# A change to a kernel

A Trainium2 kernel in raw Bass. Each change is traced through the code before it is run; then its result is given, and at the end why.

## The inputs

From the reference program:

~~~python
kernel_name = 'mk_seq_postln_d1_jaxref_r4_6ea101'
~~~

The reference program's inputs, by name, type and shape:

~~~text
L0_attn_u: float32 [1, 4096, 512]
L0_attn_W_in: float32 [512, 2320]
L0_attn_conv_w: float32 [4, 1280]
L0_attn_conv_b: float32 [1280]
L0_attn_dt_bias: float32 [16]
L0_attn_A_log: float32 [16]
L0_attn_D: float32 [16]
L0_attn_norm_scale: float32 [1024]
L0_attn_W_out: float32 [1024, 512]
L0_ffn_W_up: float32 [2048, 512]
L0_ffn_b_up: float32 [2048]
L0_ffn_W_down: float32 [256, 2048]
L0_ffn_b_down: float32 [256]
L0_ffn_W_q: float32 [1024, 256]
L0_ffn_keys: float32 [8, 64, 2, 64]
L0_ffn_down_embed: float32 [4096, 256]
L0_ffn_up_embed: float32 [4096, 512]
~~~

## The kernel

This version passes the check below. Parts that the changes do not touch are left out, as marked.

~~~python
from contextlib import ExitStack
import numpy as np
import concourse.bass as bass
from concourse import mybir
F32 = mybir.dt.float32
U32 = mybir.dt.uint32
ALU = mybir.AluOpType
ACT = mybir.ActivationFunctionType
AX = mybir.AxisListType
P = 128
T = 4096
D = 512
DI = 1024
NS = 128
NH = 16
HD = 64
TAPS = 4
CONV = DI + 2 * NS
DPROJ = 2 * DI + 2 * NS + NH
DC = 2048
DP = 256
EH = 8
TOP = 8
NK = 64
HALF = 64
NE = NK * NK
ROW = DP + D
NT = T // P
KD = D // P
KC = CONV // P
KX = DI // P
PARTS = 3
KU = DC // P
KP = DP // P
RING = 13
PICKS = EH * TOP
NG = 2 * EH
DTB = 8
EPS = 1e-5
BANK = 512
DIAGS = 4
GROUPS = ("DDD", "PPP", "DDD", "DDD", "PDD", "PP", "PDDD", "PDD", "DD", "PPD", "DDDD", "PDDD", "PPDD", "DD", "PDD", "PD", "PPPP", "P", "DDD", "PDD", "PPPD", "D")
NEW = 4
NGRP = len(GROUPS)
FIRST = [sum(len(x) for x in GROUPS[:g]) for g in range(NGRP + 1)]
KINDS = "".join(GROUPS)
PE_ROWS = [k for k in range(PICKS) if KINDS[k] == "P"]
DVE_ROWS = [k for k in range(PICKS) if KINDS[k] == "D"]
PE_GRPS = [g for g in range(NGRP) if "P" in GROUPS[g]]
NPG = len(PE_GRPS)
assert FIRST[NGRP] == PICKS and FIRST[NEW] < RING
def signal_of(k):
    return PE_GRPS.index(max(g for g in PE_GRPS if FIRST[g] <= k)) + 1
def rows_of(g, kind):
    return [k for k in range(FIRST[g], FIRST[g + 1]) if KINDS[k] == kind]
def build(nc, uT, u, W_in, W_out, W_upT, W_downT, W_q, keysT, embed, consts, iota8, conv_w, conv_b,
          dt_bias, A_log, D_cols, norm_cols, b_up, b_down, out):
    with ExitStack() as ctx:
        def sb(name, shape, dt=F32):
            return ctx.enter_context(nc.sbuf_tensor(name, shape, dt))
        def sem(name):
            return ctx.enter_context(nc.semaphore(name))
        w_in = sb("w_in", [P, KD, DPROJ])
# ... lines 64 to 66 left out
        w_key = sb("w_key", [P, KP, NG * NK])
        cst = sb("cst", [P, 4, P])
        ident, later, upto, ones = (cst[:, n, :] for n in range(4))
# ... lines 70 to 78 left out
        steps = sb("steps", [P, NT, NH])
        epsc = sb("epsc", [P, 1])
        ring = sb("ring", [P, RING, ROW])
        ut = sb("ut", [P, D])
# ... lines 83 to 93 left out
        x1 = sb("x1", [P, D])
# ... lines 95 to 106 left out
        acc = sb("acc", [P, 2, D])
# ... lines 108 to 110 left out
        diag_c = sb("diag_c", [P, DIAGS, P])
# ... lines 112 to 127 left out
        bank = [ctx.enter_context(nc.psum_tensor(f"bank{n}", [P, BANK], F32)) for n in range(8)]
        Z_BANKS, SEG_BANKS, XT_BANKS, MISC, YOFF_BANKS = (0, 2), (4, 1, 0, 2), (4, 1), 0, (2, 0)
        Y_BANKS, ST_BANKS, YT_BANKS, OP, XBC_BANKS = (6, 7), (4, 1), (2, 0), 6, (7, 2, 0)
        X1T, UP_BANKS, DOWN, HT, SIM_BANKS, SUM = 6, (4, 1, 7, 2), 6, 6, (7, 6), 5
        running = bank[3]
        stage = ring[:, :, :].rearrange("p a b -> p (a b)")
        WQ_END = NG * DP + NG * NK
        wq_stage = stage[0:HALF, 0:NG * DP].rearrange("p (g c) -> p g c", g=NG)
        key_stage = stage[0:HALF, NG * DP:WQ_END].rearrange("p (g c) -> p g c", g=NG)
        u_stage = [stage[:, a:a + DTB * D].rearrange("p (t k c) -> p t k c", t=DTB, k=KD) for a in (WQ_END, 0)]
        w_small, wdt_in = sem("w_small"), sem("wdt_in")
        w_in_in, w_out_in, w_up_in, w_down_in, wq_in = (
            sem(n) for n in ("w_in_in", "w_out_in", "w_up_in", "w_down_in", "wq_in"))
        ublk_in, ut_in, utok_in = [sem("ublk_in0"), sem("ublk_in1")], sem("ut_in"), sem("utok_in")
        row_in = [sem(f"row_in{n}") for n in range(RING)]
        out_done = sem("out_done")
        zeroed, const_made, expa_made = sem("zeroed"), sem("const_made"), sem("expa_made")
        keyw_mm, keyw_out = sem("keyw_mm"), sem("keyw_out")
        dt_mm, dt_raw, dt_act, dt_dve = sem("dt_mm"), sem("dt_raw"), sem("dt_act"), sem("dt_dve")
        xbc_mm, z_mm, seg_mm, xT_mm, cb_mm, yoff_mm, y_mm, st_mm = (
            sem(n) for n in ("xbc_mm", "z_mm", "seg_mm", "xT_mm", "cb_mm", "yoff_mm", "y_mm", "st_mm"))
        yT_mm, op_mm, x1T_mm, h1_mm, hp_mm, hT_mm, sim_mm, row_pe = (
            sem(n) for n in ("yT_mm", "op_mm", "x1T_mm", "h1_mm", "hp_mm", "hT_mm", "sim_mm", "row_pe"))
        hist_ok, raw_ok, tap_ok, xc_ok, z_ok, am_ok, e_ok, dec_ok = (
            sem(n) for n in ("hist_ok", "raw_ok", "tap_ok", "xc_ok", "z_ok", "am_ok", "e_ok", "dec_ok"))
# ... lines 153 to 163 left out
        def _(sp):
            def load_u_block(b):
                sp.dma_start(u_stage[b % 2], uT[b * DTB:(b + 1) * DTB].rearrange("t p (k c) -> p t k c", k=KD))\
                    .then_inc(ublk_in[b % 2], 16)
            sp.dma_start(wq_stage, W_q.rearrange("(g n) c -> n g c", n=HALF)).then_inc(wq_in, 16)
            sp.dma_start(key_stage, keysT).then_inc(wq_in, 16)
            load_u_block(0)
            sp.wait_ge(keyw_mm, 4)
            load_u_block(1)
            for b in range(2, NT // DTB):
                sp.wait_ge(dt_mm, b - 1)
                load_u_block(b)
            sp.dma_start(ut[:, :], uT[0]).then_inc(ut_in, 16)
            sp.wait_ge(y_ok, 2)
            sp.dma_start(u_tok, u[0]).then_inc(utok_in, 16)
            def load_ut(i):
                sp.wait_ge(z_mm, 2 * i)
                sp.dma_start(ut[:, :], uT[bass.ds(i, 1)].rearrange("t p c -> p (t c)")).then_inc(ut_in, 16)
            def load_u(i):
                sp.wait_ge(y_ok, 2 * i + 2)
                sp.dma_start(u_tok, u[bass.ds(i, 1)].rearrange("t p c -> p (t c)")).then_inc(utok_in, 16)
            def store(t):
                sp.wait_ge(o_ok, t + 1)
                sp.dma_start(out[bass.ds(t, 1)].rearrange("t p c -> p (t c)"), obuf).then_inc(out_done, 16)
            load_ut(1)
            load_u(1)
            load_ut(2)
            for i in range(2, NT - 1):
                load_u(i)
                load_ut(i + 1)
                store(i - 2)
            load_u(NT - 1)
            store(NT - 3)
            store(NT - 2)
            store(NT - 1)
            sp.wait_ge(out_done, 16 * NT + 16)
        @block.gpsimd
        def _(pool):
            pool.memset(epsc[:, :], EPS).then_inc(zeroed, 1)
            pool.memset(smb[:, :], 0.0).then_inc(out_done, 16)
            pool.memset(state[:, :], 0.0).then_inc(zeroed, 1)
            pool.memset(raw[:, :, 0:TAPS - 1], 0.0).then_inc(zeroed, 1)
            def gathers(t, half, first):
                pool.wait_ge(idx_ok, t + 1)
                for k in range(PICKS):
                    j, of = (k - RING, t) if k >= RING else (max(range(k, PICKS, RING)), t - 1)
                    if k >= RING or not first:
                        if j in PE_ROWS:
                            pool.wait_ge(row_pe, NPG * of + signal_of(j))
                        else:
                            pool.wait_ge(row_used, len(DVE_ROWS) * of + DVE_ROWS.index(j) + 1)
                    pool.indirect_dma_start(
                        out=ring[:, k % RING, :], out_offset=None, in_=embed,
                        in_offset=bass.IndirectOffsetOnAxis(ap=idx[:, half, k:k + 1], axis=0))\
                        .then_inc(row_in[k % RING], 16)
            gathers(0, 0, True)
            for j in range(0, (NT - 2) // 2):
                gathers(2 * j + 1, 1, False)
                gathers(2 * j + 2, 0, False)
            gathers(NT - 1, 1, False)
        @block.tensor
        def _(pe):
            pe.wait_ge(wq_in, 32)
            for c in range(KP):
                for b in range(2):
                    for g in range(8):
                        gg = b * 8 + g
                        m = pe.matmul(bank[2 * c + b][:, g * NK:(g + 1) * NK], wq_stage[:, gg, c * P:(c + 1) * P],
                                      key_stage[:, gg, :], start=True, stop=True)
                    m.then_inc(keyw_mm, 1)
            pe.wait_ge(wdt_in, 16)
            for b in range(NT // DTB):
                pe.wait_ge(ublk_in[b % 2], 16 * (b // 2 + 1))
                for j in range(DTB):
                    for k in range(KD):
                        m = pe.matmul(bank[4 + b][:, j * NH:(j + 1) * NH], u_stage[b % 2][:, j, k, :],
                                      w_in[:, k, DPROJ - NH:DPROJ], start=(k == 0), stop=(k == KD - 1))
                m.then_inc(dt_mm, 1)
            pe.wait_ge(w_small, 160)
            pe.wait_ge(keyw_out, 4)
            pe.wait_ge(dt_raw, NT // DTB)
            pe.wait_ge(w_in_in, 16)
            def xbc_proj(i, first, part):
                if part == 0:
                    pe.wait_ge(ut_in, 16 * i + 16)
                    if not first:
                        pe.wait_ge(y_ok, 2 * i)
                if part == 1 and not first:
                    pe.wait_ge(yT_ok, 2 * i)
                for c in range(4 * part, min(4 * part + 4, KC)):
                    for k in range(KD):
                        m = pe.matmul(bank[XBC_BANKS[part]][:, (c % 4) * P:(c % 4 + 1) * P],
                                      w_in[:, k, DI + c * P:DI + (c + 1) * P], uT_v[:, k, :],
                                      start=(k == 0), stop=(k == KD - 1))
                m.then_inc(xbc_mm, 1)
            def z_proj(i, b):
                if b == 0:
                    pe.wait_ge(tap_ok, PARTS * (i + 1))
                for k in range(KD):
                    m = pe.matmul(bank[Z_BANKS[b]][:, :], uT_v[:, k, :], w_in[:, k, b * BANK:(b + 1) * BANK],
                                  start=(k == 0), stop=(k == KD - 1))
                m.then_inc(z_mm, 1)
            def step_sums(i, b):
                if b >= 2:
                    pe.wait_ge(z_ok, 2 * i + b - 1)
                pe.wait_ge(am_ok, 4 * i + b + 1)
                pe.matmul(bank[SEG_BANKS[b]][:, :], later, seg[:, 4 * b:4 * b + 4, :],
                          start=True, stop=True).then_inc(seg_mm, 1)
            def turn_x(i):
                pe.wait_ge(xc_ok, i + 1)
                for c in range(KX):
                    if c % 4 == 0:
                        pe.wait_ge(e_ok, 4 * i + 1 + c // 4)
                    m = pe.transpose(bank[XT_BANKS[c // 4]][:, (c % 4) * P:(c % 4 + 1) * P], xc[:, c, :], ident)
                    if c % 4 == 3:
                        m.then_inc(xT_mm, 1)
                pe.wait_ge(e_ok, 4 * i + 3)
                pe.transpose(bank[MISC][:, 0:P], xc[:, KX, :], ident)
                pe.matmul(bank[MISC][:, P:2 * P], xc[:, KX, :], xc[:, KX + 1, :], start=True, stop=True)
                pe.matmul(bank[MISC][:, 2 * P:2 * P + NH], upto, cur[:, 1, :], start=True, stop=True)
                pe.matmul(bank[MISC][:, 2 * P + NH:2 * P + 2 * NH], later, cur[:, 1, :], start=True, stop=True)
                pe.matmul(bank[MISC][:, 3 * P:3 * P + NH], ones, cur[:, 1, :], start=True, stop=True)\
                    .then_inc(cb_mm, 1)
            def y_off(i, first):
                if first:
                    pe.wait_ge(zeroed, 3)
                else:
                    pe.wait_ge(st_ok, 2 * i)
                pe.wait_ge(e_ok, 4 * i + 4)
                for b in range(2):
                    if b == 1:
                        pe.wait_ge(dec_ok, 4 * i + 4)
                    m = pe.matmul(bank[YOFF_BANKS[b]][:, :], xc[:, KX + 1, :], state[:, b * BANK:(b + 1) * BANK],
                                  start=True, stop=True)
                m.then_inc(yoff_mm, 1)
            def y_diag(i, first, b):
                if b == 0:
                    if first:
                        pe.wait_ge(const_made, KX)
                    else:
                        pe.wait_ge(found_ok, 2 * i)
                    pe.wait_ge(xdt_ok, 2 * i + 2)
                    pe.wait_ge(g_ok, i + 1)
                at = bank[Y_BANKS[b]]
                for c in range(4 * b, 4 * b + 4):
                    col = (c % 4) * P
                    pe.matmul(at[:, col:col + P], xc[:, c, :], diag_d[:, c, :], start=(c % 4 == 0), stop=False,
                              skip_group_check=True)
                    for hh in (2 * c, 2 * c + 1):
                        m = pe.matmul(at[:, col + hh % 2 * HD:col + hh % 2 * HD + HD], seg[:, hh, :],
                                      xdt[:, hh * HD:(hh + 1) * HD], start=False,
                                      stop=(c % 4 == 3 and hh % 2 == 1), skip_group_check=True)
                if b == 1:
                    m.then_inc(y_mm, 1)
            def state_in(i):
                pe.wait_ge(dec_ok, 4 * i + 4)
                for b in range(2):
                    pe.wait_ge(xdec_ok, 2 * i + b + 1)
                    pe.matmul(bank[ST_BANKS[b]][:, :], btok, xdec[:, b * BANK:(b + 1) * BANK],
                              start=True, stop=True).then_inc(st_mm, 1)
            def turn_y(i):
                pe.wait_ge(y_ok, 2 * i + 2)
                for c in range(KX):
                    m = pe.transpose(bank[YT_BANKS[c // 4]][:, (c % 4) * P:(c % 4 + 1) * P], y[:, c * P:(c + 1) * P],
                                     ident)
                    if c % 4 == 3:
                        m.then_inc(yT_mm, 1)
            def out_proj(i, first, b):
                if first and b == 0:
                    pe.wait_ge(const_made, 2 * KX)
                pe.wait_ge(yT_ok, 2 * i + b + 1)
                for c in range(4 * b, 4 * b + 4):
                    m = pe.matmul(bank[OP][:, :], yT[:, c * P:(c + 1) * P], w_out[:, c, :],
                                  start=(c == 0), stop=(c == KX - 1))
                if b == 1:
                    m.then_inc(op_mm, 1)
            def turn_x1(i):
                pe.wait_ge(x1_ok, i + 1)
                for k in range(KD):
                    m = pe.transpose(bank[X1T][:, k * P:(k + 1) * P], x1_new[:, k * P:(k + 1) * P], ident)
                m.then_inc(x1T_mm, 1)
# ... lines 345 to 368 left out
            def turn_h(i, ahead):
                pe.wait_ge(h_ok, i + 1)
                for c in range(KP):
                    m = pe.transpose(bank[HT][:, c * P:(c + 1) * P], h[:, c * P:(c + 1) * P], ident)
                m.then_inc(hT_mm, 1)
            def key_scores(i, b):
                if b == 0:
                    pe.wait_ge(hT_ok, i + 1)
                for c in range(KP):
                    m = pe.matmul(bank[SIM_BANKS[b]][:, :], hT[:, c, :], w_key[:, c, b * BANK:(b + 1) * BANK],
                                  start=(c == 0), stop=(c == KP - 1))
                m.then_inc(sim_mm, 1)
# ... lines 381 to 391 left out
                def old(*which):
                    for g in which:
                        if not first:
                            weighted(i - 1, g, False)
                def new(*which):
                    for g in which:
                        weighted(i, g, first)
# ... lines 399 to 450 left out
                new(1, 2, 3)
            xbc_proj(0, True, 0)
            xbc_proj(0, True, 1)
            xbc_proj(0, True, 2)
            z_proj(0, 0)
            z_proj(0, 1)
            for b in range(4):
                step_sums(0, b)
            turn_x(0)
            y_off(0, True)
            y_diag(0, True, 0)
            y_diag(0, True, 1)
            state_in(0)
            turn_y(0)
            out_proj(0, True, 0)
            out_proj(0, True, 1)
            tile(0, True, True)
            for i in range(1, NT - 1):
                tile(i, False, True)
            tile(NT - 1, False, False)
            for g in range(NEW, NGRP):
                weighted(NT - 1, g, False)
        @block.scalar
        def _(act):
            w_in_k = W_in.rearrange("(k p) n -> p k n", p=P)
            act.dma_start(w_in[:, :, DPROJ - NH:DPROJ], w_in_k[:, :, DPROJ - NH:DPROJ]).then_inc(wdt_in, 16)
            act.dma_start(small[:, 0, :], dt_bias).then_inc(w_small, 16)
            act.dma_start(small[:, 1, :], A_log).then_inc(w_small, 16)
# ... lines 479 to 481 left out
            act.dma_start(cbias[:, :], conv_b).then_inc(w_small, 16)
            act.dma_start(dcol[:, :], D_cols).then_inc(w_small, 16)
            act.dma_start(ncol[:, :], norm_cols).then_inc(w_small, 16)
            act.dma_start(bup[:, :], b_up).then_inc(w_small, 16)
            act.dma_start(bdown[:, :], b_down).then_inc(w_small, 16)
            act.dma_start(w_in[:, :, 0:DPROJ - NH], w_in_k[:, :, 0:DPROJ - NH]).then_inc(w_in_in, 16)
            act.wait_ge(dt_mm, NT // DTB)
            act.dma_start(w_out[:, :, :], W_out.rearrange("(k p) n -> p k n", p=P)).then_inc(w_out_in, 16)
            act.dma_start(w_up[:, :, :], W_upT.rearrange("(k p) n -> p k n", p=P)).then_inc(w_up_in, 16)
            act.dma_start(w_down[:, :, :], W_downT.rearrange("(k p) n -> p k n", p=P)).then_inc(w_down_in, 16)
            act.wait_ge(w_small, 160)
            act.activation(small[:, 2, :], small[:, 1, :], ACT.Exp).then_inc(expa_made, 1)
            act.wait_ge(dt_raw, NT // DTB)
            sp_e = acc[:, 0, :]
            act.activation(sp_e, steps[:, :, :].rearrange("p a b -> p (a b)"), ACT.Abs).then_inc(dt_act, 1)
            act.wait_ge(dt_act, 1)
            act.activation(sp_e, sp_e, ACT.Exp, scale=-1.0).then_inc(dt_act, 1)
            act.wait_ge(zeroed, 3)
            def coefs(t, g):
                for k in rows_of(g, "P"):
                    n = PE_ROWS.index(k)
                    act.wait_ge(zp_ok, NGRP * t + g + 1)
                    if len(PE_ROWS) * t + n >= DIAGS:
                        act.wait_ge(row_pe, NPG * (t - (n < DIAGS)) + signal_of(PE_ROWS[n - DIAGS]))
                    act.activation(diag_c[:, n % DIAGS, :], ident, ACT.Silu, scale=zp[:, k:k + 1]).then_inc(diag_ok, 1)
                mine = rows_of(g, "D")
                if mine:
                    act.wait_ge(zp_ok, NGRP * t + g + 1)
                    act.activation(coef[:, mine[0]:mine[-1] + 1], zp[:, mine[0]:mine[-1] + 1], ACT.Silu)\
                        .then_inc(coef_ok, 1)
            def history(i):
                act.wait_ge(conv_ok, PARTS * 3 * i)
                act.activation(raw[:, :, 0:TAPS - 1], raw[:, :, P:P + TAPS - 1], ACT.Copy).then_inc(hist_ok, 1)
                act.wait_ge(hist_ok, i)
                act.wait_ge(y_mm, i)
            def inputs(i, b):
                n = min(4, KC - 4 * b)
                at = bank[XBC_BANKS[b]]
                act.wait_ge(xbc_mm, 3 * i + b + 1)
                act.activation(raw[:, 4 * b:4 * b + n, TAPS - 1:],
                               at[:, 0:n * P].rearrange("p (a c) -> p a c", a=n), ACT.Copy).then_inc(raw_ok, 1)
                for c in range(4 * b, 4 * b + n):
                    m = act.activation(xc[:, c, :], at[:, (c % 4) * P:(c % 4 + 1) * P], ACT.Identity,
                                       bias=cbias[:, c:c + 1], scale=taps[:, c, TAPS - 1:TAPS])
                m.then_inc(tap_ok, 1)
            def conv_silu(i):
                act.wait_ge(conv_ok, PARTS * 3 * (i + 1))
                act.activation(xc[:, :, :], xc[:, :, :], ACT.Silu).then_inc(xc_ok, 1)
            def masked_steps(i, which, first):
                act.wait_ge(cur_ok, 2 * i + 2)
                if not first:
                    act.wait_ge(hp_mm, i)
                for hh in which:
                    m = act.activation(seg[:, hh, :], upto, ACT.Copy, scale=cur[:, 1, hh:hh + 1])
                    if hh % 4 == 3:
                        m.then_inc(am_ok, 1)
            def gates(i, first):
                for b in range(2):
                    act.wait_ge(z_mm, 2 * i + b + 1)
                    if b == 0 and not first:
                        act.wait_ge(sim_mm, 2 * i)
                    act.activation(zs[:, b * BANK:(b + 1) * BANK], bank[Z_BANKS[b]][:, :], ACT.Silu).then_inc(z_ok, 1)
            def decays(i, first):
                for b, at in enumerate(SEG_BANKS):
                    act.wait_ge(seg_mm, 4 * i + b + 1)
                    act.activation(seg[:, 4 * b:4 * b + 4, :],
                                   bank[at][:, :].rearrange("p (a c) -> p a c", a=4), ACT.Exp).then_inc(e_ok, 1)
                act.wait_ge(cb_mm, i + 1)
                act.activation(decay[:, 0, :], bank[MISC][:, 2 * P:2 * P + NH], ACT.Exp).then_inc(dec_ok, 1)
                act.activation(decay[:, 1, :], bank[MISC][:, 3 * P:3 * P + NH], ACT.Exp).then_inc(dec_ok, 1)
                act.activation(decay[:, 2, :], bank[MISC][:, 2 * P + NH:2 * P + 2 * NH], ACT.Exp).then_inc(dec_ok, 1)
                if not first:
                    act.wait_ge(st_mm, 2 * i)
                    act.wait_ge(g_ok, i)
                act.activation(bcb[:, :, :], bank[MISC][:, 0:2 * P].rearrange("p (a c) -> p a c", a=2), ACT.Copy)\
                    .then_inc(dec_ok, 1)
            def end_decay(i, which):
                act.wait_ge(xdt_ok, 2 * i + 2)
                act.wait_ge(dec_ok, 4 * i + 3)
                for hh in which:
                    m = act.activation(xdec[:, hh * HD:(hh + 1) * HD], xdt[:, hh * HD:(hh + 1) * HD], ACT.Copy,
                                       scale=decay[:, 2, hh:hh + 1])
                m.then_inc(xdec_ok, 1)
            def state_decay(i, which):
                act.wait_ge(yoff_mm, i + 1)
                act.wait_ge(dec_ok, 4 * i + 2)
                for hh in which:
                    m = act.activation(state[:, hh * HD:(hh + 1) * HD], state[:, hh * HD:(hh + 1) * HD], ACT.Copy,
                                       scale=decay[:, 1, hh:hh + 1])
                m.then_inc(dcy_ok, 1)
            def turn_y(i):
                for b in range(2):
                    act.wait_ge(yT_mm, 2 * i + b + 1)
                    if b == 0:
                        act.wait_ge(st_mm, 2 * i + 2)
                    act.activation(yT[:, b * BANK:(b + 1) * BANK], bank[YT_BANKS[b]][:, :], ACT.Identity).then_inc(yT_ok, 1)
            def gated_squares(i):
                act.wait_ge(yT_mm, 2 * i + 2)
                act.activation(y[:, :], y[:, :], ACT.Square, accum_out=sm[:, 0:1]).then_inc(sq_ok, 1)
            def gated_rms(i):
                act.wait_ge(sq_ok, i + 1)
                act.activation(sm[:, 1:2], sm[:, 0:1], ACT.Sqrt, scale=1.0 / DI, bias=epsc[:, :]).then_inc(rms_ok, 1)
            def deviation(i):
                act.wait_ge(bn_ok, 4 * i + 3)
                act.activation(sm[:, 3:4], mv[:, 1:2], ACT.Sqrt, bias=epsc[:, :]).then_inc(ln_ok, 1)
            def turn_x1(i):
                act.wait_ge(x1T_mm, i + 1)
                act.activation(x1T, bank[X1T][:, :].rearrange("p (a c) -> p a c", a=KD), ACT.Copy).then_inc(x1T_ok, 1)
            def up_silu(i, b):
                act.wait_ge(h1_mm, 4 * i + b + 1)
                for c in range(4 * b, 4 * b + 4):
                    m = act.activation(h1T[:, c, :], bank[UP_BANKS[b]][:, (c % 4) * P:(c % 4 + 1) * P], ACT.Silu,
                                       bias=bup[:, c:c + 1])
                m.then_inc(h1_ok, 1)
            def turn_h(i):
                act.wait_ge(hT_mm, i + 1)
                act.activation(hT, bank[HT][:, 0:DP].rearrange("p (a c) -> p a c", a=KP), ACT.Copy).then_inc(hT_ok, 1)
            def soft_exp(i):
                act.wait_ge(soft_ok, 4 * i + 1)
                act.activation(raised[:, :, :], raised[:, :, :], ACT.Exp).then_inc(exp_ok, 1)
            def back_sqrt(t):
                act.wait_ge(sum_ok, 3 * t + 3)
                act.activation(smb[:, 0:1], mvb[:, 1:2], ACT.Sqrt, bias=epsc[:, :]).then_inc(ln2_ok, 1)
            def hand_over(i, first):
                act.wait_ge(h_ok, i + 1)
                if not first:
                    act.wait_ge(dot_ok, NGRP * i)
                act.activation(hcur[:, :], h[:, :], ACT.Copy).then_inc(hcur_ok, 1)
            def save_x1(i, first):
                act.wait_ge(x1_ok, i + 1)
                if not first:
                    act.wait_ge(row_used, len(DVE_ROWS) * i - len(DVE_ROWS) + 1)
                act.activation(x1[:, :], x1_new, ACT.Copy).then_inc(saved_ok, 1)
            def tile(i, first, ahead):
                def old(*which):
                    for g in which:
                        if not first:
                            coefs(i - 1, g)
                def new(*which):
                    for g in which:
                        coefs(i, g)
# ... lines 623 to 675 left out
                new(3)
            for b in range(3):
                inputs(0, b)
            masked_steps(0, range(NH), True)
            conv_silu(0)
            gates(0, True)
            decays(0, True)
            for half in (range(NH // 2), range(NH // 2, NH)):
                end_decay(0, half)
                state_decay(0, half)
            turn_y(0)
            gated_squares(0)
            gated_rms(0)
            deviation(0)
            tile(0, True, True)
            for i in range(1, NT - 1):
                tile(i, False, True)
            tile(NT - 1, False, False)
            for g in range(NEW, NGRP):
                coefs(NT - 1, g)
            back_sqrt(NT - 1)
        @block.vector
        def _(dve):
            for c in range(2 * KP):
                dve.wait_ge(keyw_mm, c + 1)
                dve.tensor_copy(w_key[:, c // 2, (c % 2) * BANK:(c % 2 + 1) * BANK], bank[c][:, :]).then_inc(keyw_out, 1)
            dve.wait_ge(w_small, 160)
            for c in range(KX):
                dve.tensor_scalar(diag_d[:, c, :], ident, dcol[:, c:c + 1], None, ALU.mult).then_inc(const_made, 1)
            sp_x = steps[:, :, :].rearrange("p a b -> p (a b)")
            sp_e, sp_p, sp_r = acc[:, 0, :], acc[:, 1, :], x1[:, :]
            for b in range(NT // DTB):
                dve.wait_ge(dt_mm, b + 1)
                dve.tensor_tensor(steps[:, b * DTB:(b + 1) * DTB, :],
                                  bank[4 + b][:, 0:DTB * NH].rearrange("p (t n) -> p t n", n=NH),
                                  small[:, 0:1, :].to_broadcast([P, DTB, NH]), ALU.add).then_inc(dt_raw, 1)
            dve.wait_ge(dt_act, 2)
            dve.tensor_scalar(sp_r, sp_e, 2.0, None, ALU.add).then_inc(dt_dve, 1)
            dve.wait_ge(dt_dve, 1)
            dve.reciprocal(sp_r, sp_r).then_inc(dt_dve, 1)
            dve.wait_ge(dt_dve, 2)
            dve.tensor_tensor(sp_r, sp_e, sp_r, ALU.mult).then_inc(dt_dve, 1)
            dve.wait_ge(dt_dve, 3)
            dve.tensor_tensor(sp_e, sp_r, sp_r, ALU.mult).then_inc(dt_dve, 1)
            dve.wait_ge(dt_dve, 4)
            dve.tensor_scalar(sp_p, sp_e, 1.0 / 17, None, ALU.mult).then_inc(dt_dve, 1)
            for n, odd in enumerate((15, 13, 11, 9, 7, 5, 3)):
                dve.wait_ge(dt_dve, 5 + n)
                dve.scalar_tensor_tensor(out=sp_p, in0=sp_p, scalar=1.0 / odd, in1=sp_e, op0=ALU.add, op1=ALU.mult)\
                    .then_inc(dt_dve, 1)
            dve.wait_ge(dt_dve, 12)
            dve.scalar_tensor_tensor(out=sp_p, in0=sp_p, scalar=1.0, in1=sp_r, op0=ALU.add, op1=ALU.mult)\
                .then_inc(dt_dve, 1)
            dve.tensor_scalar(sp_x, sp_x, 0.0, 0.5, ALU.max, ALU.mult).then_inc(dt_dve, 1)
            dve.wait_ge(dt_dve, 14)
            dve.tensor_tensor(sp_p, sp_p, sp_x, ALU.add).then_inc(dt_dve, 1)
            dve.wait_ge(dt_dve, 15)
            dve.tensor_scalar(sp_x, sp_p, 2.0, None, ALU.mult).then_inc(dt_dve, 1)
            dve.wait_ge(dt_dve, 16)
            dve.wait_ge(expa_made, 1)
            dve.wait_ge(zeroed, 3)
            def heads(ap):
                return ap.rearrange("p (n c) -> p n c", c=HD)
            def time_steps(i):
                dt_i = steps[:, bass.ds(i, 1), :]
                dve.tensor_scalar(cur[:, 0:1, :], dt_i, 1.0, None, ALU.mult).then_inc(cur_ok, 1)
                dve.scalar_tensor_tensor(out=cur[:, 1:2, :], in0=dt_i, scalar=-1.0, in1=small[:, 2:3, :],
                                         op0=ALU.mult, op1=ALU.mult).then_inc(cur_ok, 1)
            def convolve(i, j, part):
                if j == 0:
                    dve.wait_ge(tap_ok, PARTS * i + part + 1)
                else:
                    dve.wait_ge(conv_ok, PARTS * (3 * i + j - 1) + part + 1)
                for c in range(4 * part, min(4 * part + 4, KC)):
                    m = dve.scalar_tensor_tensor(out=xc[:, c, :], in0=raw[:, c, j:j + P], scalar=taps[:, c, j:j + 1],
                                                 in1=xc[:, c, :], op0=ALU.mult, op1=ALU.add)
                m.then_inc(conv_ok, 1)
            def scaled_x(i):
                for b in range(2):
                    dve.wait_ge(xT_mm, 2 * i + b + 1)
                    dve.tensor_tensor(heads(xdt[:, b * BANK:(b + 1) * BANK]), heads(bank[XT_BANKS[b]][:, :]),
                                      cur[:, 0, 8 * b:8 * b + 8].unsqueeze(2).to_broadcast([P, 8, HD]),
                                      ALU.mult).then_inc(xdt_ok, 1)
            def masked_products(i):
                dve.wait_ge(dec_ok, 4 * i + 4)
                dve.tensor_tensor(cbm, cbm, upto, ALU.mult).then_inc(cbm_ok, 1)
                dve.wait_ge(e_ok, 4 * i + 4)
                dve.wait_ge(cbm_ok, i + 1)
                dve.tensor_tensor(seg[:, :, :], seg[:, :, :], cbm.unsqueeze(1).to_broadcast([P, NH, P]),
                                  ALU.mult).then_inc(g_ok, 1)
            def scan_out(i, b):
                dve.wait_ge(yoff_mm, i + 1)
                dve.wait_ge(xdec_ok, 2 * i + 2)
                dve.wait_ge(y_mm, i + 1)
                half = slice(b * BANK, (b + 1) * BANK)
                dve.tensor_tensor(heads(y[:, half]), heads(bank[YOFF_BANKS[b]][:, :]),
                                  decay[:, 0, 8 * b:8 * b + 8].unsqueeze(2).to_broadcast([P, 8, HD]),
                                  ALU.mult).then_inc(yoff_ok, 1)
            def scan_add(i, b):
                half = slice(b * BANK, (b + 1) * BANK)
                dve.wait_ge(yoff_ok, 2 * i + b + 1)
                dve.tensor_tensor(y[:, half], y[:, half], bank[Y_BANKS[b]][:, :], ALU.add).then_inc(y_half, 1)
            def scan_gate(i, b):
                half = slice(b * BANK, (b + 1) * BANK)
                dve.wait_ge(z_ok, 2 * i + 2)
                dve.wait_ge(y_half, 2 * i + b + 1)
                dve.tensor_tensor(y[:, half], y[:, half], zs[:, half], ALU.mult).then_inc(y_ok, 1)
            def new_state(i):
                dve.wait_ge(dcy_ok, 2 * i + 2)
                for b in range(2):
                    dve.wait_ge(st_mm, 2 * i + b + 1)
                    dve.tensor_tensor(state[:, b * BANK:(b + 1) * BANK], state[:, b * BANK:(b + 1) * BANK],
                                      bank[ST_BANKS[b]][:, :], ALU.add).then_inc(st_ok, 1)
            def residual(i):
                dve.wait_ge(rms_ok, i + 1)
                dve.reciprocal(sm[:, 2:3], sm[:, 1:2]).then_inc(rr_ok, 1)
                dve.wait_ge(rr_ok, i + 1)
                dve.wait_ge(op_mm, i + 1)
                dve.wait_ge(utok_in, 16 * i + 16)
                dve.scalar_tensor_tensor(out=x1_new, in0=bank[OP][:, :], scalar=sm[:, 2:3], in1=u_tok,
                                         op0=ALU.mult, op1=ALU.add).then_inc(bn_ok, 1)
                dve.wait_ge(bn_ok, 4 * i + 1)
                dve.bn_stats(st6[:, :], x1_new).then_inc(bn_ok, 1)
                dve.wait_ge(bn_ok, 4 * i + 2)
                dve.bn_aggr(mv[:, :], st6[:, :]).then_inc(bn_ok, 1)
            def norm1(i):
                dve.wait_ge(ln_ok, i + 1)
                dve.reciprocal(sm[:, 4:5], sm[:, 3:4]).then_inc(bn_ok, 1)
                dve.wait_ge(bn_ok, 4 * i + 4)
                dve.tensor_scalar(x1_new, x1_new, mv[:, 0:1], sm[:, 4:5], ALU.subtract, ALU.mult).then_inc(x1_ok, 1)
            def private(i, first):
                dve.wait_ge(hp_mm, i + 1)
                if not first:
                    dve.wait_ge(hcur_ok, i)
                dve.tensor_tensor(h[:, :], bank[DOWN][:, 0:DP], bdown[:, :], ALU.add).then_inc(h_ok, 1)
            def top_half(i, b):
                dve.wait_ge(sim_mm, 2 * i + b + 1)
                for g in range(8 * b, 8 * b + 8):
                    m = dve.max(out=v1[:, g, :], in_=bank[SIM_BANKS[b]][:, (g % 8) * NK:(g % 8 + 1) * NK])
                m.then_inc(top1_ok, 1)
            def find_half(i, b):
                dve.wait_ge(top1_ok, 2 * i + b + 1)
                for g in range(8 * b, 8 * b + 8):
                    m = dve.max_index(i1[:, g, :], v1[:, g, :], bank[SIM_BANKS[b]][:, (g % 8) * NK:(g % 8 + 1) * NK])
                m.then_inc(found_ok, 1)
            def pair_sums(i):
                dve.wait_ge(top1_ok, 2 * i + 2)
                dve.wait_ge(saved_ok, i + 1)
                dve.tensor_tensor(allsc.rearrange("p n (a b) -> p n a b", a=TOP),
                                  v1[:, 0:EH, :].unsqueeze(3).to_broadcast([P, EH, TOP, TOP]),
                                  v1[:, EH:NG, :].unsqueeze(2).to_broadcast([P, EH, TOP, TOP]), ALU.add).then_inc(pair_ok, 1)
            def top_pairs(i):
                dve.wait_ge(pair_ok, i + 1)
                for n in range(EH):
                    m = dve.max(out=v2[:, n, :], in_=allsc[:, n, :])
                m.then_inc(top2_ok, 1)
            def shifted(i):
                dve.wait_ge(top2_ok, 4 * i + 1)
                dve.tensor_tensor(raised[:, :, :], v2[:, :, :], v2[:, :, 0:1].to_broadcast([P, EH, TOP]), ALU.subtract)\
                    .then_inc(soft_ok, 1)
            def find_pairs(i):
                dve.wait_ge(top2_ok, 4 * i + 1)
                for n in range(EH):
                    m = dve.max_index(pk[:, n, :], v2[:, n, :], allsc[:, n, :])
                m.then_inc(top2_ok, 1)
            def places(i):
                dve.wait_ge(top2_ok, 4 * i + 2)
                dve.tensor_scalar(place[:, 1, :, :], pk[:, :, :], TOP - 1, None, ALU.bitwise_and).then_inc(top2_ok, 1)
                dve.wait_ge(top2_ok, 4 * i + 3)
                dve.tensor_scalar(pk[:, :, :], pk[:, :, :], 3, None, ALU.logical_shift_right).then_inc(top2_ok, 1)
            def picked(i):
                dve.wait_ge(found_ok, 2 * i + 2)
                dve.wait_ge(top2_ok, 4 * i + 4)
                for n in range(TOP):
                    dve.scalar_tensor_tensor(out=hot[:, :, :, n], in0=place[:, :, :, :].rearrange("p b n k -> p (b n) k"),
                                             scalar=float(n), in1=i1[:, :, n:n + 1].to_broadcast([P, NG, TOP]),
                                             op0=ALU.is_equal, op1=ALU.mult).then_inc(pick_ok, 1)
            def numbers(i):
                dve.wait_ge(pick_ok, TOP * (i + 1))
                dve.tensor_reduce(ixy[:, :, :], hot.rearrange("p (b n) k a -> p b (n k) a", b=2), AX.X, ALU.add).then_inc(ixy_ok, 1)
                dve.wait_ge(ixy_ok, i + 1)
                dve.scalar_tensor_tensor(out=idx[:, bass.ds(i % 2, 1), :], in0=ixy[:, 0:1, :], scalar=float(NK), in1=ixy[:, 1:2, :],
                                         op0=ALU.mult, op1=ALU.add).then_inc(idx_ok, 1)
# ... lines 859 to 868 left out
            def uses(k):
                return len(range(k % RING, PICKS, RING))
            def dot(t, k, last):
                dve.wait_ge(row_in[k % RING], 16 * (uses(k) * t + k // RING + 1))
                m = dve.scalar_tensor_tensor(out=ring[:, k % RING, 0:DP], in0=ring[:, k % RING, 0:DP], scalar=1.0,
                                             in1=hcur[:, :], op0=ALU.mult, op1=ALU.mult,
                                             accum_out=zp[:, k:k + 1])
                if last:
                    m.then_inc(dot_ok, 1)
            def times_prob(t, g):
                dve.wait_ge(dot_ok, NGRP * t + g + 1)
                dve.tensor_tensor(zp[:, FIRST[g]:FIRST[g + 1]], zp[:, FIRST[g]:FIRST[g + 1]],
                                  prob[:, :, :].rearrange("p n k -> p (n k)")[:, FIRST[g]:FIRST[g + 1]],
                                  ALU.mult).then_inc(zp_ok, 1)
# ... lines 883 to 894 left out
            COEFS = [sum("D" in x for x in GROUPS[:g + 1]) for g in range(NGRP)]
            def weigh_all(t, g, first):
                mine = rows_of(g, "D")
                if mine:
                    dve.wait_ge(coef_ok, COEFS[-1] * t + COEFS[g])
                for k in mine:
                    weigh(t, k, first)
# ... lines 902 to 915 left out
            def back_sum(t):
                dve.wait_ge(row_used, len(DVE_ROWS) * (t + 1))
                dve.wait_ge(row_pe, NPG * (t + 1))
                dve.tensor_tensor(total, total, bank[SUM][:, :], ALU.add).then_inc(sum_ok, 1)
                dve.wait_ge(sum_ok, 3 * t + 1)
                dve.bn_stats(st6b[:, :], total).then_inc(sum_ok, 1)
                dve.wait_ge(sum_ok, 3 * t + 2)
                dve.bn_aggr(mvb[:, :], st6b[:, :]).then_inc(sum_ok, 1)
            def back_norm(t):
                dve.wait_ge(ln2_ok, t + 1)
                dve.reciprocal(smb[:, 1:2], smb[:, 0:1]).then_inc(r2_ok, 1)
                dve.wait_ge(r2_ok, t + 1)
                dve.wait_ge(out_done, 16 * t + 16)
                dve.tensor_scalar(obuf, total, mvb[:, 0:1], smb[:, 1:2], ALU.subtract, ALU.mult)\
                    .then_inc(o_ok, 1)
            def tile(i, first, ahead):
                def old(*which):
                    for g in which:
                        if not first:
                            group(i - 1, g, False)
                def new(*which):
                    for g in which:
                        group(i, g, first)
# ... lines 939 to 1012 left out
                    convolve(0, j, part)
            dve.wait_ge(w_out_in, 16)
            for c in range(KX):
                dve.tensor_scalar(w_out[:, c, :], w_out[:, c, :], ncol[:, c:c + 1], None, ALU.mult)\
                    .then_inc(const_made, 1)
            scaled_x(0)
            masked_products(0)
            for part in (scan_out, scan_add, scan_gate):
                part(0, 0)
                part(0, 1)
            new_state(0)
            residual(0)
            norm1(0)
            tile(0, True, True)
            for i in range(1, NT - 1):
                tile(i, False, True)
            tile(NT - 1, False, False)
            for g in range(NEW, NGRP):
                group(NT - 1, g, False)
            weigh_all(NT - 1, NGRP - 1, False)
            back_sum(NT - 1)
            back_norm(NT - 1)
def kernel(L0_attn_u, L0_attn_W_in, L0_attn_conv_w, L0_attn_conv_b, L0_attn_dt_bias, L0_attn_A_log, L0_attn_D,
# ... lines 1036 to 1039 left out
    def a(x):
        return np.asarray(x)
    def c(x):
        return np.ascontiguousarray(x)
    def rows(x):
        return c(np.broadcast_to(a(x)[None, :], (P, x.shape[0])))
    def cols(x, n):
        return c(a(x).reshape(n, P).T)
# ... lines 1048 to 1073 left out
    args = [nc.dram_tensor(n, x.shape, mybir.dt.from_np(x.dtype), kind="ExternalInput").ap() for n, x in arrays.items()]
    args.append(nc.dram_tensor("out", (NT, P, D), F32, kind="ExternalOutput").ap())
# ... lines 1076 to 1079 left out
~~~

## The check

Each version is built for the chip and then run in the instruction-level simulator with its race detector on. The run must end, and the outputs must be finite and agree with the reference within bounds. A version can fail by a data race, a semaphore race, a deadlock, NaN or inf, wrong values, a read of memory that it has not written, or a refusal by the build. The simulator fills memory that was never written with NaN and refuses most reads of bytes that still belong to an earlier tile.

## Change 1, to the kernel above

~~~diff
--- before.py
+++ after.py
@@ -135,6 +135,11 @@
         wq_stage = stage[0:HALF, 0:NG * DP].rearrange("p (g c) -> p g c", g=NG)
         key_stage = stage[0:HALF, NG * DP:WQ_END].rearrange("p (g c) -> p g c", g=NG)
         u_stage = [stage[:, a:a + DTB * D].rearrange("p (t k c) -> p t k c", t=DTB, k=KD) for a in (WQ_END, 0)]
+        dt_banks = (3, 5)
+        dt_stage = [acc[:, 1, :], x1[:, :]]
+        soft_buf = {0: [acc[:, 0, n * P:(n + 1) * P] for n in range(3)],
+                    1: [acc[:, 0, 0:3 * P], acc[:, 1, 0:3 * P], diag_c[:, 0:3, :].rearrange("p a b -> p (a b)")]}
+        soft_tiles = {0: slice(0, DTB), 1: slice(DTB, NT)}
         w_small, wdt_in = sem("w_small"), sem("wdt_in")
         w_in_in, w_out_in, w_up_in, w_down_in, wq_in = (
             sem(n) for n in ("w_in_in", "w_out_in", "w_up_in", "w_down_in", "wq_in"))
@@ -143,7 +148,8 @@
         out_done = sem("out_done")
         zeroed, const_made, expa_made = sem("zeroed"), sem("const_made"), sem("expa_made")
         keyw_mm, keyw_out = sem("keyw_mm"), sem("keyw_out")
-        dt_mm, dt_raw, dt_act, dt_dve = sem("dt_mm"), sem("dt_raw"), sem("dt_act"), sem("dt_dve")
+        dt_mm, dt_copied, dt_turned, dt_raw, dt_act, dt_dve = (
+            sem(n) for n in ("dt_mm", "dt_copied", "dt_turned", "dt_raw", "dt_act", "dt_dve"))
         xbc_mm, z_mm, seg_mm, xT_mm, cb_mm, yoff_mm, y_mm, st_mm = (
             sem(n) for n in ("xbc_mm", "z_mm", "seg_mm", "xT_mm", "cb_mm", "yoff_mm", "y_mm", "st_mm"))
         yT_mm, op_mm, x1T_mm, h1_mm, hp_mm, hT_mm, sim_mm, row_pe = (
@@ -168,12 +174,13 @@
             sp.dma_start(wq_stage, W_q.rearrange("(g n) c -> n g c", n=HALF)).then_inc(wq_in, 16)
             sp.dma_start(key_stage, keysT).then_inc(wq_in, 16)
             load_u_block(0)
+            sp.dma_start(ut[:, :], uT[0]).then_inc(ut_in, 16)
             sp.wait_ge(keyw_mm, 4)
+            sp.wait_ge(dt_mm, 2)
             load_u_block(1)
             for b in range(2, NT // DTB):
-                sp.wait_ge(dt_mm, b - 1)
+                sp.wait_ge(dt_mm, 2 * b - 2)
                 load_u_block(b)
-            sp.dma_start(ut[:, :], uT[0]).then_inc(ut_in, 16)
             sp.wait_ge(y_ok, 2)
             sp.dma_start(u_tok, u[0]).then_inc(utok_in, 16)
             def load_ut(i):
@@ -232,16 +239,29 @@
                                       key_stage[:, gg, :], start=True, stop=True)
                     m.then_inc(keyw_mm, 1)
             pe.wait_ge(wdt_in, 16)
-            for b in range(NT // DTB):
+            def dt_proj(b):
                 pe.wait_ge(ublk_in[b % 2], 16 * (b // 2 + 1))
+                if b > 0:
+                    pe.wait_ge(dt_raw, b)
+                for half in range(2):
+                    for k in range(KD):
+                        m = pe.matmul(bank[dt_banks[half]][0:NH, :].rearrange("p (t c) -> p t c", t=DTB // 2),
+                                      w_in[:, k, DPROJ - NH:DPROJ],
+                                      u_stage[b % 2][:, half * DTB // 2:(half + 1) * DTB // 2, k, :],
+                                      start=(k == 0), stop=(k == KD - 1))
+                    m.then_inc(dt_mm, 1)
+            def turn_dt(b):
+                pe.wait_ge(dt_copied, 2 * b + 2)
                 for j in range(DTB):
-                    for k in range(KD):
-                        m = pe.matmul(bank[4 + b][:, j * NH:(j + 1) * NH], u_stage[b % 2][:, j, k, :],
-                                      w_in[:, k, DPROJ - NH:DPROJ], start=(k == 0), stop=(k == KD - 1))
-                m.then_inc(dt_mm, 1)
+                    at = dt_stage[j // (DTB // 2)]
+                    col = j % (DTB // 2) * P
+                    m = pe.transpose(bank[dt_banks[0]][:, j * NH:(j + 1) * NH], at[0:NH, col:col + P],
+                                     ident[0:NH, 0:NH])
+                m.then_inc(dt_turned, 1)
+            dt_proj(0)
             pe.wait_ge(w_small, 160)
+            turn_dt(0)
             pe.wait_ge(keyw_out, 4)
-            pe.wait_ge(dt_raw, NT // DTB)
             pe.wait_ge(w_in_in, 16)
             def xbc_proj(i, first, part):
                 if part == 0:
@@ -454,14 +474,20 @@
             xbc_proj(0, True, 2)
             z_proj(0, 0)
             z_proj(0, 1)
+            dt_proj(1)
             for b in range(4):
                 step_sums(0, b)
             turn_x(0)
+            turn_dt(1)
             y_off(0, True)
+            dt_proj(2)
             y_diag(0, True, 0)
             y_diag(0, True, 1)
+            turn_dt(2)
             state_in(0)
+            dt_proj(3)
             turn_y(0)
+            turn_dt(3)
             out_proj(0, True, 0)
             out_proj(0, True, 1)
             tile(0, True, True)
@@ -485,17 +511,23 @@
             act.dma_start(bup[:, :], b_up).then_inc(w_small, 16)
             act.dma_start(bdown[:, :], b_down).then_inc(w_small, 16)
             act.dma_start(w_in[:, :, 0:DPROJ - NH], w_in_k[:, :, 0:DPROJ - NH]).then_inc(w_in_in, 16)
-            act.wait_ge(dt_mm, NT // DTB)
+            def copy_dt(b):
+                for half in range(2):
+                    act.wait_ge(dt_mm, 2 * b + half + 1)
+                    act.activation(dt_stage[half][0:NH, :], bank[dt_banks[half]][0:NH, :], ACT.Copy).then_inc(dt_copied, 1)
+            def soft_parts(n):
+                act.wait_ge(dt_raw, 1 if n == 0 else NT // DTB)
+                act.activation(soft_buf[n][0].rearrange("p (t c) -> p t c", c=NH), steps[:, soft_tiles[n], :], ACT.Abs)\
+                    .then_inc(dt_act, 1)
+                act.wait_ge(dt_act, 2 * n + 1)
+                act.activation(soft_buf[n][0], soft_buf[n][0], ACT.Exp, scale=-1.0).then_inc(dt_act, 1)
+            copy_dt(0)
             act.dma_start(w_out[:, :, :], W_out.rearrange("(k p) n -> p k n", p=P)).then_inc(w_out_in, 16)
             act.dma_start(w_up[:, :, :], W_upT.rearrange("(k p) n -> p k n", p=P)).then_inc(w_up_in, 16)
             act.dma_start(w_down[:, :, :], W_downT.rearrange("(k p) n -> p k n", p=P)).then_inc(w_down_in, 16)
             act.wait_ge(w_small, 160)
             act.activation(small[:, 2, :], small[:, 1, :], ACT.Exp).then_inc(expa_made, 1)
-            act.wait_ge(dt_raw, NT // DTB)
-            sp_e = acc[:, 0, :]
-            act.activation(sp_e, steps[:, :, :].rearrange("p a b -> p (a b)"), ACT.Abs).then_inc(dt_act, 1)
-            act.wait_ge(dt_act, 1)
-            act.activation(sp_e, sp_e, ACT.Exp, scale=-1.0).then_inc(dt_act, 1)
+            soft_parts(0)
             act.wait_ge(zeroed, 3)
             def coefs(t, g):
                 for k in rows_of(g, "P"):
@@ -679,14 +711,18 @@
             masked_steps(0, range(NH), True)
             conv_silu(0)
             gates(0, True)
+            copy_dt(1)
             decays(0, True)
+            copy_dt(2)
             for half in (range(NH // 2), range(NH // 2, NH)):
                 end_decay(0, half)
                 state_decay(0, half)
+            copy_dt(3)
             turn_y(0)
             gated_squares(0)
             gated_rms(0)
             deviation(0)
+            soft_parts(1)
             tile(0, True, True)
             for i in range(1, NT - 1):
                 tile(i, False, True)
@@ -702,36 +738,40 @@
             dve.wait_ge(w_small, 160)
             for c in range(KX):
                 dve.tensor_scalar(diag_d[:, c, :], ident, dcol[:, c:c + 1], None, ALU.mult).then_inc(const_made, 1)
-            sp_x = steps[:, :, :].rearrange("p a b -> p (a b)")
-            sp_e, sp_p, sp_r = acc[:, 0, :], acc[:, 1, :], x1[:, :]
-            for b in range(NT // DTB):
-                dve.wait_ge(dt_mm, b + 1)
+            def raw_dt(b):
+                dve.wait_ge(dt_turned, b + 1)
                 dve.tensor_tensor(steps[:, b * DTB:(b + 1) * DTB, :],
-                                  bank[4 + b][:, 0:DTB * NH].rearrange("p (t n) -> p t n", n=NH),
+                                  bank[dt_banks[0]][:, 0:DTB * NH].rearrange("p (t n) -> p t n", n=NH),
                                   small[:, 0:1, :].to_broadcast([P, DTB, NH]), ALU.add).then_inc(dt_raw, 1)
-            dve.wait_ge(dt_act, 2)
-            dve.tensor_scalar(sp_r, sp_e, 2.0, None, ALU.add).then_inc(dt_dve, 1)
-            dve.wait_ge(dt_dve, 1)
-            dve.reciprocal(sp_r, sp_r).then_inc(dt_dve, 1)
-            dve.wait_ge(dt_dve, 2)
-            dve.tensor_tensor(sp_r, sp_e, sp_r, ALU.mult).then_inc(dt_dve, 1)
-            dve.wait_ge(dt_dve, 3)
-            dve.tensor_tensor(sp_e, sp_r, sp_r, ALU.mult).then_inc(dt_dve, 1)
-            dve.wait_ge(dt_dve, 4)
-            dve.tensor_scalar(sp_p, sp_e, 1.0 / 17, None, ALU.mult).then_inc(dt_dve, 1)
-            for n, odd in enumerate((15, 13, 11, 9, 7, 5, 3)):
-                dve.wait_ge(dt_dve, 5 + n)
-                dve.scalar_tensor_tensor(out=sp_p, in0=sp_p, scalar=1.0 / odd, in1=sp_e, op0=ALU.add, op1=ALU.mult)\
+            def softplus(n):
+                e, p, r = soft_buf[n]
+                x = steps[:, soft_tiles[n], :].rearrange("p a b -> p (a b)")
+                at = 16 * n
+                dve.wait_ge(dt_act, 2 * n + 2)
+                dve.tensor_scalar(r, e, 2.0, None, ALU.add).then_inc(dt_dve, 1)
+                dve.wait_ge(dt_dve, at + 1)
+                dve.reciprocal(r, r).then_inc(dt_dve, 1)
+                dve.wait_ge(dt_dve, at + 2)
+                dve.tensor_tensor(r, e, r, ALU.mult).then_inc(dt_dve, 1)
+                dve.wait_ge(dt_dve, at + 3)
+                dve.tensor_tensor(e, r, r, ALU.mult).then_inc(dt_dve, 1)
+                dve.wait_ge(dt_dve, at + 4)
+                dve.tensor_scalar(p, e, 1.0 / 17, None, ALU.mult).then_inc(dt_dve, 1)
+                for m, odd in enumerate((15, 13, 11, 9, 7, 5, 3)):
+                    dve.wait_ge(dt_dve, at + 5 + m)
+                    dve.scalar_tensor_tensor(out=p, in0=p, scalar=1.0 / odd, in1=e, op0=ALU.add, op1=ALU.mult)\
+                        .then_inc(dt_dve, 1)
+                dve.wait_ge(dt_dve, at + 12)
+                dve.scalar_tensor_tensor(out=p, in0=p, scalar=1.0, in1=r, op0=ALU.add, op1=ALU.mult)\
                     .then_inc(dt_dve, 1)
-            dve.wait_ge(dt_dve, 12)
-            dve.scalar_tensor_tensor(out=sp_p, in0=sp_p, scalar=1.0, in1=sp_r, op0=ALU.add, op1=ALU.mult)\
-                .then_inc(dt_dve, 1)
-            dve.tensor_scalar(sp_x, sp_x, 0.0, 0.5, ALU.max, ALU.mult).then_inc(dt_dve, 1)
-            dve.wait_ge(dt_dve, 14)
-            dve.tensor_tensor(sp_p, sp_p, sp_x, ALU.add).then_inc(dt_dve, 1)
-            dve.wait_ge(dt_dve, 15)
-            dve.tensor_scalar(sp_x, sp_p, 2.0, None, ALU.mult).then_inc(dt_dve, 1)
-            dve.wait_ge(dt_dve, 16)
+                dve.tensor_scalar(x, x, 0.0, 0.5, ALU.max, ALU.mult).then_inc(dt_dve, 1)
+                dve.wait_ge(dt_dve, at + 14)
+                dve.tensor_tensor(p, p, x, ALU.add).then_inc(dt_dve, 1)
+                dve.wait_ge(dt_dve, at + 15)
+                dve.tensor_scalar(x, p, 2.0, None, ALU.mult).then_inc(dt_dve, 1)
+                dve.wait_ge(dt_dve, at + 16)
+            raw_dt(0)
+            softplus(0)
             dve.wait_ge(expa_made, 1)
             dve.wait_ge(zeroed, 3)
             def heads(ap):
@@ -1016,13 +1056,17 @@
                 dve.tensor_scalar(w_out[:, c, :], w_out[:, c, :], ncol[:, c:c + 1], None, ALU.mult)\
                     .then_inc(const_made, 1)
             scaled_x(0)
+            raw_dt(1)
             masked_products(0)
+            raw_dt(2)
             for part in (scan_out, scan_add, scan_gate):
                 part(0, 0)
                 part(0, 1)
             new_state(0)
+            raw_dt(3)
             residual(0)
             norm1(0)
+            softplus(1)
             tile(0, True, True)
             for i in range(1, NT - 1):
                 tile(i, False, True)
~~~

### Trace

1. Hunks in order.
 - Names: `dt_banks = (3, 5)`; `dt_stage` over `acc[:, 1, :]` and `x1`; `soft_buf` over `acc` and `diag_c`; `soft_tiles`.
 - Semaphores `dt_copied` and `dt_turned` are added.
 - SP: `ut` is loaded earlier; `dt_mm` thresholds become 2 before block 1, then `2 * b - 2`.
 - PE: `dt_proj(b)` writes banks 3 and 5 on partitions 0:16; `turn_dt(b)` transposes into bank 3; `pe.wait_ge(dt_raw, NT // DTB)` is gone; blocks 1 to 3 are spread over tile 0.
 - ACT: `copy_dt`, `soft_parts` replace the single Abs/Exp pass.
 - DVE: `raw_dt`, `softplus(0)` and `softplus(1)` replace the single softplus.

2. SP loads. WQ_END = 16*256 + 16*64 = 5120. Block 0 occupies columns 5120:9216, block 1 columns 0:4096, in a ring of 13*768 = 9984. Block 1 overwrites `wq_stage`, closed by `sp.wait_ge(keyw_mm, 4)`. Block 2 reuses slot 0 after `dt_mm` 2, when both halves of `dt_proj(0)` have completed. Block 3 reuses slot 1 after `dt_mm` 4. Both thresholds match two increments per block. The `ut` load has no earlier writer or reader, and its count of 16 still meets `16 * i + 16`.

3. `dt_proj` shapes. The stationary operand is [128, 16]. The moving operand is four tiles of 128 columns, 512 in all, and the output is 16 partitions by 512 fp32, exactly one 2 KiB bank. For half 1 the slice is 4:8. `start=(k == 0)` opens each group over its whole bank. The operands are legal.

4. What was in banks 3 and 5 before `dt_proj(0)`? The key loop writes `bank[2 * c + b]` for c, b in 0..1, so banks 0, 1, 2, 3. The last group, c=1, b=1, is bank 3 and brings `keyw_mm` to 4. Vector then performs, for c=3, `dve.wait_ge(keyw_mm, c + 1)` and `dve.tensor_copy(w_key[:, 1, BANK:2 * BANK], bank[3][:, :])`, incrementing `keyw_out` to 4. That read covers all 128 partitions and all 512 columns of bank 3.

5. Does PE hold `dt_proj(0)` until that read is done? The waits between the key loop and its first matmul are `pe.wait_ge(wdt_in, 16)` and `pe.wait_ge(ublk_in[0], 16)`. For b=0 the wait on `dt_raw` is skipped. `wdt_in` comes from an ACT DMA that waits for nothing. `ublk_in[0]` comes from `load_u_block(0)`, which SP issues before any wait. Neither carries anything from Vector.

 The line that would carry it, `pe.wait_ge(keyw_out, 4)`, stands after both `dt_proj(0)` and `turn_dt(0)`. The matmul with half=0 targets `bank[3][0:NH, :]`, bytes that the Vector copy reads. Vector and TensorE are independent engines, so nothing orders the copy before the overwrite. In the former code this gap was harmless because the projection used banks 4 to 7.

6. What would the overlap do? "PSUM — Partial Sum Buffer" in the Trainium skill says that a TensorE write and a VectorE read of the same bank and quadrant at once is a collision, error and wrong data, and that the hardware does not arbitrate. Even without an exact overlap in time, the write can replace key values in partitions 0:16 before they are copied. This is an unordered write after read on bank 3. Bank 5 has no earlier user in the key loop, so half 1 is clean.

7. Does `turn_dt(0)` share the gap? Its waits are `w_small` 160 and `dt_copied` 2. ACT's `copy_dt(0)` waits only on `dt_mm` 1 and 2, so that chain again does not include Vector's key copy. The transposes write columns 0:128 on every partition of bank 3, and are unordered with the copy too. ACT's read of bank 3 is also unordered with Vector's read of the same bank, which the same page counts as a collision if they meet.

8. The later blocks. `dt_proj(1)` waits for `dt_raw` 1. Vector's `raw_dt(0)` waits for `dt_turned` 1, whose transposes waited for `dt_copied` 2. So reads of banks 3 and 5 and of both stages by block 0 precede block 1's writes. `copy_dt(1)` overwrites the stages after `dt_mm` 3, which follows `dt_raw` 1. Blocks 2 and 3 follow the same chain with `dt_raw` 2 and 3.

9. Could the spread stages deadlock? For block 1, PE posts `dt_mm` 4 before `step_sums`; ACT runs `copy_dt(1)` after `gates`, whose `z_mm` is already posted; `turn_dt(1)` follows `turn_x(0)`, which needs `e_ok` 3 from `decays`, after the copy. Vector's `raw_dt(1)` comes after `scaled_x(0)`, fed by `turn_x(0)`.

 For block 2, `y_off(0)` needs `dec_ok` 4, delivered before `copy_dt(2)`. `y_diag` needs `g_ok` 1 from `masked_products(0)`, which stands before `raw_dt(2)`. For block 3, `state_in` needs `xdec_ok` from ACT, before `copy_dt(3)`; `turn_y` needs `y_ok` 2 from `scan_gate`, before `raw_dt(3)`. No cycle appears.

10. Softplus. Part 0 covers 8*16 = 128 elements in three 128-column pieces of `acc[:, 0]`; the dt stages use `acc[:, 1]` and `x1`, disjoint. Part 1 covers 24*16 = 384 elements, and each buffer has 384. `dt_act` reaches 2 then 4, matching `2 * n + 2`; `dt_dve` takes 16 increments per part: five, seven, one, one, one, one. `acc[:, 1]` was last read by `turn_dt(3)`, ordered through `dt_turned` 4 and `raw_dt(3)`. Tile 0's time steps lie in the first part. The bodies of `tile` and `group` are left out, so later uses of bank 5 and `diag_c` are not judged here.

11. Weighing. One fault stands: bank 3 is read by Vector's fourth key copy and written by `dt_proj(0)` with no semaphore path between them, on every schedule. It comes in the prologue, ahead of any numerical consequence in `w_key`. The forecast is a data race report on PSUM bank 3.

Verdict before the run: it fails with a data race (chance of passing: 4 in 100).

### Result

The version failed with a data race.

~~~text
PsumBankConflict: PSUM bank conflict (core 0): DVE READ(bank3) and the earlier PE WRITE(bank3) both use PSUM bank 3, partitions 0-31, and nothing orders them: the earlier instruction is PE instruction #36 and engine DVE is only synchronized with PE instructions through #32.
Prior Instruction I-8511 :  PE Matmult out=[dt.float32@bank3_set:[[512, 16], [1, 512]]] in=[dt.float32@ring_set+5504:[[9984, 128], [512, 4], [1, 128]], dt.float32@w_in_set+9264:[[9280, 128], [1, 16]]] start_tensor_calc=False stop_tensor_calc=True tile_size=(128, 32) tile_position=(0, 0)  update:S[dt_mm]++1
Current Instruction I-26056 : DVE TensorCopy wait:S[keyw_mm]>=4 out=[dt.float32@w_key_set+1536:[[2048, 128], [1, 512]]] in=[dt.float32@bank3_set:[[512, 128], [1, 512]]]  update:S[keyw_out]++1
~~~

## Trying a fix

Steps 4 and 5 found this fault: I-26056, the fourth key copy with `keyw_mm` at 4, reads bank 3, while PE instruction #36, I-8511 from `dt_proj(0)` half 0, writes it before `pe.wait_ge(keyw_out, 4)`. DVE is synchronized with PE only through #32.

~~~diff
--- before.py
+++ after.py
@@ -259,8 +259,8 @@
                                      ident[0:NH, 0:NH])
                 m.then_inc(dt_turned, 1)
+            pe.wait_ge(keyw_out, 4)
             dt_proj(0)
             pe.wait_ge(w_small, 160)
             turn_dt(0)
-            pe.wait_ge(keyw_out, 4)
             pe.wait_ge(w_in_in, 16)
             def xbc_proj(i, first, part):
~~~

The fourth key copy raises `keyw_out` to 4, so the projection, its ACT copy and the transposes now all follow the read of bank 3. The copies wait only on `keyw_mm`, which PE has already posted, so no cycle forms, and no count changes. The remaining risk is a hidden fault over bank 3, bank 5 or `diag_c` in the left-out bodies of `tile`. The printed chains for blocks 1 to 3 hold, so passing is likely. Chance of passing: 85 in 100.

The patched version passed the check.

The run confirms that `pe.wait_ge(keyw_out, 4)` ahead of `dt_proj(0)` removes the race, and it shows no second fault; the patched version was not run on a chip. The patch cures the fault. It gives up the overlap of `dt_proj(0)` with the key copies, half 1 on bank 5 included. The wait would also serve inside `dt_proj`, for block 0, before the first matmul.

## Why change 1 failed

The deciding rule, in the message and on the Trainium skill's page "PSUM — Partial Sum Buffer", is that two engines' accesses to one bank and quadrant must be ordered. Before the change the projection used `bank[4 + b]`, and the `keyw_out` wait stood before the later stages. A chip could be harmed too: the overlap raises a collision, and an early write replaces keys before they are copied (not run on a chip).

The trace in hindsight. The trace's forecast was right, and steps 4 and 5 decided it. Step 7's further exposure, `turn_dt(0)` and ACT's copy on bank 3 against the same key copy, is closed by the same wait in the patched version, since both follow `dt_proj(0)`. The patched version keeps the staging otherwise unchanged, and its pass supports steps 8 to 10 on ordering, deadlock and softplus under the simulator. Step 10 left later uses of bank 5 and `diag_c` in omitted lines open; the pass reports no fault there, which settles nothing about a chip.

To carry over. When a stage is moved to other PSUM banks, list the last reads and writes by other engines in each new bank and the quadrants that the stage touches, and check that each is ordered before the stage's first access there, by a direct wait or a chain of waits, and not merely by a wait later in the queue.
